# Transformer block with linear attention, rotary softmax attention and low-rank GELU feed-forward

A Trainium2 kernel in raw Bass, and a series of changes to it. Each change is traced through the code, then its result is given.

The kernel pipelines 16 batches of 256 tokens through linear attention, rotary softmax attention and a low-rank feed-forward, with each engine running its own instruction stream and semaphores carrying every cross-engine dependency. The tensor engine writes into the PSUM tiles `SC`, `FR` and `BK`; the scalar engine evaluates exponentials, GELU and rounded high parts; the vector engine takes row maxima, statistics and low parts; GpSimd and the DMA queue handle splits, rescaling and transfers. Many operands are held as a rounded high part and a residue, so a product sums high·high, high·low and low·high terms. The last batch has its own `last_step`, in which score chunks alternate between `SC[0]` and `SC[1]`. The feed-forward then runs over eight blocks of 512 tokens, with `s_p_ev`, `s_gelu`, `s_h_mm`, `s_u2_mm` and `s_y3` counting its stages.

## The inputs

The reference program's inputs, by name, type and shape:

~~~text
x: float32 [16, 256, 256]
ctx_1024: float32 [16, 256, 256]
itok_BxSx2_0_63: int32 [16, 256, 2]
L0_attn_qkv_weight: float32 [768, 256]
L0_attn_proj_weight: float32 [256, 256]
L0_attn_proj_bias: float32 [256]
L0_xattn_Wq: float32 [256, 256]
L0_xattn_Wk: float32 [256, 256]
L0_xattn_Wv: float32 [256, 256]
L0_xattn_Wo: float32 [256, 256]
L0_xattn_bo: float32 [256]
L0_ffn_U1: float32 [256, 64]
L0_ffn_V1: float32 [64, 1024]
L0_ffn_b1: float32 [1024]
L0_ffn_U2: float32 [1024, 64]
L0_ffn_V2: float32 [64, 256]
L0_ffn_b2: float32 [256]
~~~

## The kernel

This version passes the check below. Parts that the changes do not touch are left out, as marked.

~~~python
from contextlib import ExitStack
import numpy as np
import concourse.bass as bass
from concourse import mybir
F32 = mybir.dt.float32
F32R = mybir.dt.float32r
F16 = mybir.dt.float16
I32 = mybir.dt.int32
U32 = mybir.dt.uint32
ALU = mybir.AluOpType
ACT = mybir.ActivationFunctionType
AX = mybir.AxisListType
P = 128
B, T, C = 16, 256, 256
TT = T // P
CC = C // P
H1, D1 = 32, 8
G1 = P // D1
H2, D2 = 16, 16
PR = 2 * D2
TR = P // 2
SR = PR + D2
NB = 3
HEADS = [8 * c + 2 * e + 4 * s + f for c in range(CC) for e in range(2) for s in range(2) for f in range(2)]
NQ = 8
HC = 4
HP = 32
VW = P + G1
R, F = 64, 1024
FB = 512
NFB = B * T // FB
NF = F // P
SCALE = float(D2) ** -0.5
LN_EPS = 1e-5
DEN_EPS = 1e-15
MAX_UNIT = 256.0
MAX_CLAMP = 1.6e7
MAGIC = 1.5 * 2.0 ** 23
TWO_PI = 2 * np.pi
PI_A = 6.28125
PI_B = float(np.float32(np.float32((TWO_PI - PI_A) * 2 ** 20).round() / 2 ** 20))
PI_C = float(np.float32(TWO_PI - PI_A - PI_B))
HALF_PI = float(np.float32(np.pi / 2))
PI_LOW = 3.1415925
def wait(eng, sem, value):
    if not isinstance(value, int) or value > 0:
        eng.wait_ge(sem, value)
def build(nc, a):
    ctx = ExitStack()
    with ctx:
        def sb(name, shape, dt=F32):
            return ctx.enter_context(nc.sbuf_tensor(name, shape, dt))
        def pb(name, shape, dt=F32):
            return ctx.enter_context(nc.psum_tensor(name, shape, dt))
        def sem(name):
            return ctx.enter_context(nc.semaphore(name))
        def parts(name, shape):
            return sb(name + "_h", shape, F32R), sb(name + "_l", shape, F32R)
# ... lines 59 to 69 left out
        b_ff1 = sb("b_ff1", [P, NF])
        b_p1 = sb("b_p1", [P, C])
        b_o2 = sb("b_o2", [P, C])
        b_ff2 = sb("b_ff2", [P, C])
        ident = sb("ident", [P, P])
        ident16 = sb("ident16", [P, P], F16)
        vk_mask = sb("vk_mask", [P, VW])
        freq = sb("freq", [P, 1])
        minus_half = sb("minus_half", [P, TT])
        tables = sb("tables", [P, B * T])
        cos_t, sin_t = (tables[:, i * B * T // 2:(i + 1) * B * T // 2].bitcast(F16) for i in range(2))
        p_up = tables[:].bitcast(F32R)
        probs = sb("probs", [P, 4, HC, T])
        p_fm = sb("p_fm", [P, B * T], F32R)
        x2b = sb("x2b", [P, 2, TT, C])
        early = probs[:].rearrange("p s h t -> p (s h t)")
        x2b_flat = x2b[:].rearrange("p s t c -> p (s t c)")
        pos = early[:, 0:T].bitcast(I32)
        ang = early[:, T:2 * T]
        turns = early[:, 2 * T:4 * T].rearrange("p (k t) -> p k t", k=2)
        red = early[:, 4 * T:6 * T].rearrange("p (k t) -> p k t", k=2)
# ... lines 91 to 139 left out
        p_hi = sb("p_hi", [P, T], F32R)
        gel = early.rearrange("p (g t) -> p g t", t=FB)
        qf_fm = [t[:].rearrange("p c t -> p (c t)") for t in xs_fm]
        x2_blk = x_tm
        y3 = x_fm
        st3 = sb("st3", [P, 2, TT, 6])
        mv3 = sb("mv3", [P, 2, TT, 2])
        ve3 = sb("ve3", [P, 2, TT])
        nm3 = sb("nm3", [P, 2, TT])
        rs3 = sb("rs3", [P, 2, TT])
        y_out = c_fm
        SC = [pb(f"SC{i}", [P, HC, T]) for i in range(2)]
        FR = [pb(f"FR{i}", [P, 512]) for i in range(2)]
        BK = [pb(f"BK{i}", [P, 512]) for i in range(2)]
        s_stage = [sem(f"s_stage{i}") for i in range(10)]
        s_early_const = sem("s_early_const")
        s_w_rest = sem("s_w_rest")
        s_b_p1, s_b_o2, s_b_ff2 = sem("s_b_p1"), sem("s_b_o2"), sem("s_b_ff2")
        s_pos = sem("s_pos")
# ... lines 159 to 168 left out
        s_x2_in = [sem(f"s_x2_in{i}") for i in range(2)]
        s_out = [sem(f"s_out{i}") for i in range(2)]
        s_w_hi, s_w_lo, s_ff_lo = sem("s_w_hi"), sem("s_w_lo"), sem("s_ff_lo")
        s_qo_lo = sem("s_qo_lo")
        s_half, s_ones, s_v_ones = map(sem, ("s_half", "s_ones", "s_v_ones"))
        s_zeros, s_k_zeros, s_q_zeros = map(sem, ("s_zeros", "s_k_zeros", "s_q_zeros"))
        s_x_hi, s_xs, s_c_hi, s_cs = map(sem, ("s_x_hi", "s_xs", "s_c_hi", "s_cs"))
        s_lin_hi = sem("s_lin_hi")
        s_att_hi, s_att_raw = sem("s_att_hi"), sem("s_att_raw")
        s_p_up = sem("s_p_up")
        s_x1_hi, s_p_hi, s_qf_hi = sem("s_x1_hi"), sem("s_p_hi"), sem("s_qf_hi")
        s_ang, s_red = sem("s_ang"), sem("s_red")
        s_tab = sem("s_tab")
        s_q1_mm, s_kv1_mm, s_k2_mm, s_v2_mm, s_vk_mm, s_lin_mm = map(
            sem, ("s_q1_mm", "s_kv1_mm", "s_k2_mm", "s_v2_mm", "s_vk_mm", "s_lin_mm"))
        s_lint_mm, s_proj_mm, s_x1t_mm, s_q2_mm = map(sem, ("s_lint_mm", "s_proj_mm", "s_x1t_mm", "s_q2_mm"))
        s_s1_mm, s_shift_mm, s_s2_mm, s_pv_mm = map(sem, ("s_s1_mm", "s_shift_mm", "s_s2_mm", "s_pv_mm"))
        s_wo_mm, s_x2t_mm, s_p_mm = map(sem, ("s_wo_mm", "s_x2t_mm", "s_p_mm"))
        s_h_mm, s_u2_mm, s_ff_mm = map(sem, ("s_h_mm", "s_u2_mm", "s_ff_mm"))
        s_q1_ev, s_kv1_ev, s_k2_ev, s_v2_ev, s_vk_ev, s_lin_ev = map(
            sem, ("s_q1_ev", "s_kv1_ev", "s_k2_ev", "s_v2_ev", "s_vk_ev", "s_lin_ev"))
        s_lint_ev, s_proj_ev, s_x1t_ev, s_q2_ev = map(sem, ("s_lint_ev", "s_proj_ev", "s_x1t_ev", "s_q2_ev"))
        s_max, s_shift_ev, s_exp = map(sem, ("s_max", "s_shift_ev", "s_exp"))
        s_pvc_ev, s_pvd_ev = sem("s_pvc_ev"), sem("s_pvd_ev")
        s_att_ev, s_attt_ev, s_wo_ev, s_x2t_ev, s_p_ev = map(
            sem, ("s_att_ev", "s_attt_ev", "s_wo_ev", "s_x2t_ev", "s_p_ev"))
        s_gelu, s_qf_ev, s_y3 = map(sem, ("s_gelu", "s_qf_ev", "s_y3"))
        s_q_part, s_k_part = sem("s_q_part"), sem("s_k_part")
        s_q_rot, s_k_rot = sem("s_q_rot"), sem("s_k_rot")
        s_k_rope, s_q_rope = sem("s_k_rope"), sem("s_q_rope")
        s_lin_den = sem("s_lin_den")
        s_shift_part, s_shift = sem("s_shift_part"), sem("s_shift")
        s_rden2 = sem("s_rden2")
        s_st1, s_mv1, s_ve1 = sem("s_st1"), sem("s_mv1"), sem("s_ve1")
        s_st2, s_mv2, s_ve2 = sem("s_st2"), sem("s_mv2"), sem("s_ve2")
        s_st3, s_mv3, s_ve3 = sem("s_st3"), sem("s_mv3"), sem("s_ve3")
        s_rs1, s_rs2, s_rs3 = sem("s_rs1"), sem("s_rs2"), sem("s_rs3")
        s_mr1 = sem("s_mr1")
        s_xb, s_x1, s_x1b, s_x2, s_x2b, s_y = map(sem, ("s_xb", "s_x1", "s_x1b", "s_x2", "s_x2b", "s_y"))
        s_apart = sem("s_apart")
        def wait_apart(eng, sem, value):
            wait(eng, sem, value)
            eng.sem_inc(s_apart, 1)
        N_W_REST = 5
        N_K_DMA, N_Q_DMA = 4, 2
        def on(i):
            return 0 <= i < B
        LAST = B - 1
        S1_GROUPS = (0, 2, 1, 3)
        def flat(ap):
            return ap.rearrange("p a b -> p (a b)")
# ... lines 220 to 225 left out
        N_STAGED = [16, 16, 16, 16, 16, 16, 16, 16, 32, 32]
        KV1, KV1_C1, Q1, K2, V2, P1, Q2, O2, V1, DD2 = range(10)
        N_DVE_LO = 6
        SA, SB = SC
# ... lines 230 to 233 left out
        def _(sp):
            def load_x_fm(m):
                wait(sp, s_xs, m - 1)
                sp.dma_start(x_fm[:, m % 2], a["x_fm"][m]).then_inc(s_x_fm[m % 2], 16)
            def load_x_tm(m):
                wait(sp, s_proj_ev, m - 1)
                sp.dma_start(x_tm[:, m % 2], a["x_tm"][m]).then_inc(s_x_tm[m % 2], 16)
            def load_c(m):
                wait(sp, s_cs, m - 1)
                sp.dma_start(c_fm[:, m % 2], a["c_fm"][m]).then_inc(s_c_fm[m % 2], 16)
            def place_k(n):
                sp.wait_ge(s_k_rope, n + 1)
                wait(sp, s_s2_mm, NQ * (n - 2))
                for e in range(2):
                    for s in range(2):
# ... lines 249 to 253 left out
            def place_q(n):
                sp.wait_ge(s_q_rope, n + 1)
                grp = q_grp[n % NB][:].rearrange("p (c e) t -> p e c t", e=2)
                for s in range(2):
                    src, dst = TR * s + PR, TR * s
                    sp.dma_start(grp[dst:dst + PR, 1], grp[src:src + PR, 0]).then_inc(s_q_placed[n % NB], 16)
            def stage_in(k, dst, name):
                sp.dma_start(dst, a[name]).then_inc(s_stage[k], 16)
# ... lines 262 to 292 left out
            def tables_in(lo, hi, done):
                for i, dst in enumerate((cos_t, sin_t)):
                    sp.dma_start(dst[:, lo:hi], a["rope"][i].rearrange("c h f n -> (c h f) n")[:, lo:hi].unsqueeze(0)
                                 .broadcast_to([8, D2, hi - lo])).then_inc(done, 16)
            def tables_of_pair(k):
                tables_in((2 * k + 2) * T, (2 * k + 4) * T, s_tab_in[k % 2])
            tables_in(0, 2 * T, s_tab_first)
            def keep(q):
                sp.wait_ge(s_x2b, q + 1)
                sp.dma_start(a["x2"][q], x2b[:, q % 2]).then_inc(s_x2_out[q % 2], 16)
# ... lines 303 to 337 left out
            def fetch(i, h):
                sp.dma_start(x2_blk[:, h], a["x2"][bass.ds(2 * i + h, 1)].rearrange("o p t c -> (o p) t c")
                             ).then_inc(s_x2_in[h], 16)
            def ffn_block(i, more=True):
                for h in range(2):
                    if more:
                        sp.wait_ge(s_y3, 2 * i + h + 1)
                        fetch(i + 1, h)
                for h in range(2):
                    sp.wait_ge(s_y, 4 * i + 2 * h + 2)
                    sp.dma_start(a["out"][bass.ds(2 * i + h, 1)].rearrange("o p t c -> (o p) t c"),
                                 y_out[:, h]).then_inc(s_out[h], 16)
# ... lines 350 to 363 left out
        def _(pool):
# ... lines 365 to 372 left out
            def split_x(m):
                split_in(m, x_fm, xs_fm, s_x_fm, ((s_kv1_mm, 2 * m), (s_q1_mm, m)), s_x_hi, s_xs)
            def split_c(m):
                split_in(m, c_fm, cs_fm, s_c_fm, ((s_v2_mm, m), (s_k2_mm, m)), s_c_hi, s_cs)
# ... lines 377 to 415 left out
            def att_lo(p):
                pool.wait_ge(s_att_hi, p + 1)
                pool.wait_ge(s_att_raw, p + 1)
                pool.tensor_tensor(flat(att_fm[1][:]), flat(att_raw[:]), flat(att_fm[0][:]).bitcast(F32), ALU.subtract
                                   ).then_inc(s_attt_ev, 1)
# ... lines 421 to 449 left out
            def step(b):
                n, m, p, q = b + 2, b + 3, b - 1, b - 2
                if on(q):
                    norm2(q)
                if on(n):
                    rstd1(n)
                if on(m + 1):
                    split_x(m + 1)
                if on(p):
                    att_scale(p)
                if on(n):
                    rope_k(n)
                if on(p):
                    att_lo(p)
                if on(m):
                    residual_bias(m)
                if on(q):
                    keep_x2(q)
                if on(n):
                    rope_q(n)
                if on(n):
                    residual2(n)
                if on(m):
                    split_c(m)
# ... lines 474 to 482 left out
            def weights_lo(k, done):
                pool.wait_ge(s_w_hi, k + 1)
                src, hi, lo = split[k]
                pool.tensor_tensor(lo, src, hi.bitcast(F32), ALU.subtract).then_inc(done, 1)
# ... lines 487 to 493 left out
            residual_bias(1)
            pool.wait_ge(s_q_rope, 1)
            rope_k(1)
            split_c(2)
# ... lines 498 to 530 left out
        def _(act):
# ... lines 532 to 537 left out
            def weights_hi(k):
                act.wait_ge(s_stage[k], N_STAGED[k])
                src, hi, _ = split[k]
                act.activation(hi, src, ACT.Copy).then_inc(s_w_hi, 1)
# ... lines 542 to 545 left out
            act.activation(tab[:, 1], red[:, 0], ACT.Sin).then_inc(s_tab, 1)
            act.activation(tab[:, 2], red[:, 0], ACT.Sin, scale=-1.0).then_inc(s_tab, 1)
            act.wait_ge(s_ones, 1)
            def ev_q1(m):
                act.wait_ge(s_q1_mm, m + 1)
                act.activation(q1_fm[:].rearrange("p c t -> p (c t)"), BK[0][:], ACT.Relu).then_inc(s_q1_ev, 1)
            def ev_kv1(m, t, src):
                act.wait_ge(s_kv1_mm, 2 * m + t + 1)
                act.activation(kv1_tm[:, t, :, 0:P], src[:].rearrange("p (c e) -> p c e", e=P),
                               ACT.Relu).then_inc(s_kv1_ev, 1)
# ... lines 556 to 562 left out
            def ev_k2(n, src=FR[0]):
                act.wait_ge(s_k2_mm, n + 1)
                wait(act, s_k_rope, n)
                act.activation(flat(k16[:]), src[:], ACT.Copy).then_inc(s_k2_ev, 1)
            def ev_q2(n, src=FR[0]):
                act.wait_ge(s_q2_mm, n + 1)
                wait(act, s_q_rope, n)
                act.activation(flat(q16[:]), src[:], ACT.Copy).then_inc(s_q2_ev, 1)
            def ev_shift(b):
                act.wait_ge(s_shift_mm, b + 1)
                act.activation(q_grp[b % NB][TR + PR:P], shift_t16[TR + PR:P].unsqueeze(1).broadcast_to([PR, HC, T]),
                               ACT.Copy).then_inc(s_shift_ev, 1)
            def ev_lint(m, src=FR[0]):
                act.wait_ge(s_lint_mm, m + 1)
                act.activation(flat(lin_fm[0][:]), src[:], ACT.Copy).then_inc(s_lin_hi, 1)
            def norm1(n):
                act.wait_ge(s_mr1, n + 1)
                wait(act, s_x1b, n)
                for t in range(TT):
                    act.activation(x1_tm[:, t], y1[:, t], ACT.Identity, bias=mr1[:, t:t + 1],
                                   scale=rs1[:, t:t + 1]).then_inc(s_x1, 1)
            def ev_att(p):
                act.wait_ge(s_att_raw, p + 1)
                wait(act, s_wo_mm, p)
                act.activation(flat(att_fm[0][:]), flat(att_raw[:]), ACT.Copy).then_inc(s_att_hi, 1)
            def ev_x1(n, src=FR[0]):
                act.wait_ge(s_x1t_mm, n + 1)
                act.activation(flat(x1_fm[0][:]), src[:], ACT.Copy).then_inc(s_x1_hi, 1)
            def ev_x2t(q):
                act.wait_ge(s_x2t_mm, q + 1)
                act.activation(x2_fm[:].rearrange("p c t -> p (c t)"), FR[1][:], ACT.Copy).then_inc(s_x2t_ev, 1)
            def ev_p(q):
                act.wait_ge(s_p_mm, q + 1)
                wait(act, s_p_ev, q)
                act.activation(p_hi[R:P], FR[1][R:P, 0:T], ACT.Copy).then_inc(s_p_hi, 1)
                act.activation(p_fm[0:R, q * T:(q + 1) * T], FR[1][0:R, 0:T], ACT.Copy).then_inc(s_p_hi, 1)
            def exp_chunk(b, j):
                if b == 0 and j == 0:
                    act.wait_ge(s_tab_out, 16 * 8)
                    act.wait_ge(s_w_lo, N_DVE_LO)
                    act.wait_ge(s_qo_lo, 2)
                    act.wait_ge(s_ff_lo, 2)
                act.wait_ge(s_s2_mm, NQ * b + j + 1)
                wait(act, s_pv_mm, NQ * b + j - 3)
                act.activation(probs[:, j % 4], (SC[j % 2] if b == LAST else SB)[:], ACT.Exp, scale=SCALE).then_inc(s_exp, 1)
            def step(b):
                n, m, p, q = b + 2, b + 3, b - 1, b - 2
                if on(p):
                    exp_chunk(p, 7)
                if on(b):
                    ev_shift(b)
                if on(m):
                    ev_kv1(m, 0, FR[1])
                    ev_q1(m)
                if on(b):
                    exp_chunk(b, 0)
                if on(m):
                    ev_kv1(m, 1, FR[0])
                if on(b):
                    exp_chunk(b, 1)
                if on(n):
                    norm1(n)
                if on(n):
                    ev_k2(n)
                if on(b):
                    exp_chunk(b, 2)
                if on(n):
                    ev_x1(n)
                if on(b):
                    exp_chunk(b, 3)
                if on(p):
                    ev_att(p)
                if on(q):
                    ev_x2t(q)
                if on(n):
                    ev_q2(n)
                if on(q):
                    ev_p(q)
                if on(b):
                    exp_chunk(b, 4)
                if on(b):
                    exp_chunk(b, 5)
                if on(n):
                    ev_v2(n)
                if on(m):
                    ev_lint(m)
                if on(b):
                    exp_chunk(b, 6)
# ... lines 651 to 669 left out
            ev_kv1(2, 0, BK[1])
            ev_kv1(2, 1, FR[1])
            weights_hi(V1)
            ev_q1(2)
            norm1(1)
            weights_hi(DD2)
            ev_x1(1, FR[1])
            ev_q2(1)
            ev_lint(2, FR[1])
            def last_step():
                exp_chunk(LAST - 1, 7)
                ev_shift(LAST)
                exp_chunk(LAST, 0)
                exp_chunk(LAST, 1)
                ev_x2t(LAST - 2)
                exp_chunk(LAST, 2)
                exp_chunk(LAST, 3)
                ev_p(LAST - 2)
                exp_chunk(LAST, 4)
                ev_att(LAST - 1)
                exp_chunk(LAST, 5)
                exp_chunk(LAST, 6)
                exp_chunk(LAST, 7)
            for b in range(LAST):
                step(b)
            last_step()
            act.preload_act_table(ACT.Gelu_apprx_tanh)
            act.sem_inc(s_gelu, 4)
            def gelu(i, f):
                if not isinstance(i, int) or i > 0:
                    act.wait_ge(s_u2_mm, NF * i - NF + f + 1)
                act.wait_ge(s_h_mm, NF * i + f + 1)
                act.activation(gel[:, f], SC[f % 4 // 2][:].rearrange("p h t -> p (h t)")[
                    :, FB * (f % 2):FB * (f % 2) + FB], ACT.Gelu_apprx_tanh,
                    bias=b_ff1[:, f:f + 1]).then_inc(s_gelu, 1)
            def ev_qf(i):
                act.wait_ge(s_u2_mm, NF * i + NF)
                act.activation(qf_fm[0][:], FR[0][:], ACT.Copy).then_inc(s_qf_hi, 1)
            act.wait_ge(s_pv_mm, NQ * B - 2)
            for f in range(4):
                gelu(0, f)
            act.wait_ge(s_pv_mm, NQ * B)
# ... lines 712 to 732 left out
        def _(dve):
# ... lines 734 to 751 left out
            def weights_lo(k):
                dve.wait_ge(s_w_hi, k + 1)
                src, hi, lo = split[k]
                dve.tensor_tensor(lo, src, hi.bitcast(F32), ALU.subtract).then_inc(s_w_lo, 1)
# ... lines 756 to 768 left out
            def vk(n, src=FR[1]):
                dve.wait_ge(s_vk_mm, n + 1)
                dve.tensor_tensor(vk_sb[:], src[:, 0:CC * VW].rearrange("p (c e) -> p c e", c=CC),
                                  vk_mask[:].unsqueeze(1).broadcast_to([P, CC, VW]), ALU.mult).then_inc(s_vk_ev, 1)
# ... lines 773 to 787 left out
            def turn_halves(dst, src, s_rot):
                dve.stream_shuffle(dst[:].bitcast(U32), src[:].bitcast(U32), [i ^ (D2 // 4) for i in range(32)]
                                   ).then_inc(s_rot, 1)
            def k_halves(n):
                dve.wait_ge(s_k2_ev, n + 1)
                turn_halves(k_rot, k16, s_k_rot)
            def rope_k_first():
# ... lines 795 to 799 left out
                dve.wait_ge(s_k_part, 2)
                dve.tensor_tensor(k_rope[:], k_cos[:], k_sin[:], ALU.add).then_inc(s_k_rope, 1)
            def q_halves(n):
                dve.wait_ge(s_q2_ev, n + 1)
                turn_halves(rot, q16, s_q_rot)
# ... lines 805 to 812 left out
            def rope_q_sum(n):
                wait(dve, s_s2_mm, NQ * (n - 2))
                dve.wait_ge(s_q_part, 2 * n + 2)
                dve.tensor_tensor(q_grp[n % NB][:].rearrange("p (c e) t -> p e c t", e=2)[:, 0], q_cos[:], q_sin[:],
                                  ALU.add).then_inc(s_q_rope, 1)
            def lint(n, src=FR[0]):
                dve.wait_ge(s_lin_hi, n + 1)
                dve.tensor_tensor(flat(lin_fm[1][:]), src[:], flat(lin_fm[0][:]).bitcast(F32), ALU.subtract
                                  ).then_inc(s_lint_ev, 1)
            def add1(n, src=FR[1]):
                dve.wait_ge(s_proj_mm, n + 1)
                dve.wait_ge(s_xb, n + 1)
                wait(dve, s_x1, 2 * n)
                dve.tensor_tensor(y1[:], src[:].rearrange("p (t c) -> p t c", t=TT), x_tm[:, n % 2], ALU.add
                                  ).then_inc(s_proj_ev, 1)
# ... lines 828 to 835 left out
            def stats1(n):
                stats(y1, (s_proj_ev, n + 1), st1, s_st1, mv1, s_mv1, 2 * n)
                dve.tensor_scalar(ve1[:], mv1[:, :, 1], LN_EPS, None, ALU.add).then_inc(s_ve1, 1)
                dve.tensor_scalar(nm1[:], mv1[:, :, 0], -1.0, None, ALU.mult).then_inc(s_ve1, 1)
            def ev_x1(n, src=FR[0]):
                dve.wait_ge(s_x1_hi, n + 1)
                dve.tensor_tensor(flat(x1_fm[1][:]), src[:], flat(x1_fm[0][:]).bitcast(F32), ALU.subtract
                                  ).then_inc(s_x1t_ev, 1)
            def ev_p(p):
                dve.wait_ge(s_p_hi, 2 * p + 2)
                dve.tensor_tensor(p_fm[R:P, p * T:(p + 1) * T], FR[1][R:P, 0:T], p_hi[R:P].bitcast(F32),
                                  ALU.subtract).then_inc(s_p_ev, 1)
            def row_max(b, c, src=SA):
                t, q = c % TT, S1_GROUPS[c // TT]
                dve.wait_ge(s_s1_mm, NQ * b + c + 1)
                dve.tensor_reduce(nmax[:, t, :, 2 * q:2 * q + 2], src[:].rearrange("p (s f) t -> p s f t", s=2),
                                  AX.X, ALU.max, negate=True).then_inc(s_max, 1)
            def shift(b):
                dve.wait_ge(s_max, NQ * b + NQ)
# ... lines 855 to 860 left out
                dve.scalar_tensor_tensor(out[:, :, 7], out[:, :, 6], -MAX_UNIT, src,
                                         ALU.mult, ALU.add).then_inc(s_shift, 1)
            def ev_shift(b):
                dve.wait_ge(s_shift_mm, b + 1)
                dve.tensor_copy(q_grp[b % NB][PR:2 * PR], shift_t16[PR:2 * PR].unsqueeze(1).broadcast_to([PR, HC, T])
                                ).then_inc(s_shift_ev, 1)
            def turn_pv(b, half):
                dve.wait_ge(s_pv_mm, NQ * b + NQ // 2 * (half + 1))
                dve.transpose(o_tok[:, 2 * half:2 * half + 2].rearrange("p q b r -> p (q b r)"), BK[half][:]
                              ).then_inc((s_pvc_ev, s_pvd_ev)[half], 1)
            def att_norm(p):
                dve.wait_ge(s_pvc_ev, p + 1)
                dve.wait_ge(s_pvd_ev, p + 1)
                dve.reciprocal(rden2[:], o_tok[:, :, :, D2]).then_inc(s_rden2, 1)
            def att_turn(p):
                dve.wait_ge(s_att_ev, 2 * p + 2)
                wait(dve, s_attt_ev, p)
                dve.transpose(flat(att_raw[:]), flat(lin_tm[:])).then_inc(s_att_raw, 1)
            def raise_p(i):
                if i == 0:
                    dve.wait_ge(s_q_rope, B)
                    dve.wait_ge(s_k_rope, B)
                dve.wait_ge(s_p_ev, 2 * i + 2)
                dve.tensor_copy(p_up[R:P, i * FB:(i + 1) * FB], p_fm[0:R, i * FB:(i + 1) * FB]).then_inc(s_p_up, 1)
            def add2(p, src=BK[1]):
                dve.wait_ge(s_wo_mm, p + 1)
                dve.wait_ge(s_x1b, p + 1)
                wait(dve, s_x2, 2 * p)
                dve.tensor_tensor(y2[:], src[:].rearrange("p (t c) -> p t c", t=TT), x1b[:, p % NB], ALU.add
                                  ).then_inc(s_wo_ev, 1)
            def stats2(p):
                stats(y2, (s_wo_ev, p + 1), st2, s_st2, mv2, s_mv2, 2 * p)
                dve.tensor_scalar(ve2[:], mv2[:, :, 1], LN_EPS, None, ALU.add).then_inc(s_ve2, 1)
                dve.tensor_scalar(nm2[:], mv2[:, :, 0], -1.0, None, ALU.mult).then_inc(s_ve2, 1)
            def step(b):
                n1, n, m, p, q = b + 1, b + 2, b + 3, b - 1, b - 2
                if on(n):
                    add1(n)
                if on(b):
                    ev_shift(b)
                if on(n1):
                    row_max(n1, 0)
                if on(q):
                    stats2(q)
                if on(n1):
                    row_max(n1, 1)
                if on(n):
                    stats1(n)
                if on(p):
                    turn_pv(p, 1)
                if on(n1):
                    row_max(n1, 2)
                if on(p):
                    att_norm(p)
                if on(n1):
                    row_max(n1, 3)
                if on(n):
                    k_halves(n)
                if on(p):
                    att_turn(p)
                if on(n):
                    ev_x1(n)
                if on(m):
                    vk(m)
                if on(n1):
                    row_max(n1, 4)
                if on(n):
                    q_halves(n)
                if on(q):
                    ev_p(q)
                if on(p):
                    add2(p)
                if on(n1):
                    row_max(n1, 5)
                if on(b):
                    turn_pv(b, 0)
                if on(m):
                    lin(m)
                if on(n1):
                    row_max(n1, 6)
                if on(m):
                    lint(m)
                if on(n1):
                    row_max(n1, 7)
                    shift(n1)
# ... lines 946 to 974 left out
            row_max(0, 6)
            row_max(0, 7, SB)
            shift(0)
            for b in range(LAST):
                step(b)
            ev_shift(LAST)
            stats2(LAST - 2)
            turn_pv(LAST - 1, 1)
            att_norm(LAST - 1)
            raise_p(0)
            raise_p(1)
            att_turn(LAST - 1)
            raise_p(2)
            raise_p(3)
            ev_p(LAST - 2)
            raise_p(4)
            turn_pv(LAST, 0)
            raise_p(5)
            raise_p(6)
            add2(LAST - 1, FR[0])
            turn_pv(LAST, 1)
            att_norm(LAST)
            stats2(LAST - 1)
            att_turn(LAST)
            ev_p(LAST - 1)
            add2(LAST)
            stats2(LAST)
            def ffn_block(i):
                dve.wait_ge(s_qf_hi, i + 1)
                dve.tensor_tensor(qf_fm[1][:], FR[0][:], qf_fm[0][:].bitcast(F32), ALU.subtract
                                  ).then_inc(s_qf_ev, 1)
                for h in range(2):
                    dve.wait_ge(s_ff_mm, 2 * i + h + 1)
                    dve.wait_ge(s_x2_in[h], 16 * (i + 1))
                    if not isinstance(i, int) or i > 0:
                        dve.wait_ge(s_y, 4 * i - 2 + 2 * h)
                    dve.tensor_tensor(y3[:, h], BK[h][:].rearrange("p (t c) -> p t c", t=TT), x2_blk[:, h], ALU.add
                                      ).then_inc(s_y3, 1)
                for h in range(2):
                    stats(y3[:, h], (s_y3, 2 * i + h + 1), st3[:, h], s_st3, mv3[:, h], s_mv3, 4 * i + 2 * h)
                    dve.tensor_scalar(ve3[:, h], mv3[:, h, :, 1], LN_EPS, None, ALU.add).then_inc(s_ve3, 1)
                    dve.tensor_scalar(nm3[:, h], mv3[:, h, :, 0], -1.0, None, ALU.mult).then_inc(s_ve3, 1)
            ffn_block(0)
            ev_p(LAST)
            raise_p(NFB - 1)
            with dve.Fori(1, NFB) as i:
                ffn_block(i)
        @block.tensor
        def _(pe):
            def product(out, lhs, rhs, chunks=range(CC)):
                for c in chunks:
                    for k, (i, j) in enumerate(((0, 0), (0, 1), (1, 0))):
                        mm = pe.matmul(out, lhs(i, c), rhs(j, c), start=(c + k == 0), stop=(c + k == CC + 1))
                return mm
# ... lines 1029 to 1033 left out
            def q1(m):
                if m >= 3:
                    pe.wait_ge(s_v2_ev, m - 1)
                feature_major(BK[0], w_q1, 0, xs_fm).then_inc(s_q1_mm, 1)
# ... lines 1038 to 1044 left out
            def kv1_first():
                pe.wait_ge(s_xs, 1)
                for c in range(CC):
                    pe.wait_ge(s_w_lo, KV1 + c + 1)
                    for t in range(TT):
                        mm = product((FR[1], FR[0])[t][:], lambda i, c: xs_fm[i][:, c, t * P:(t + 1) * P],
                                     lambda i, c: w_kv1[i][:, c], chunks=(c,))
                        if c == CC - 1:
                            mm.then_inc(s_kv1_mm, 1)
            def project(dst, src, w, t):
                return product(dst[:, t * C:(t + 1) * C], lambda i, c: src[i][:, c, t * P:(t + 1) * P],
                               lambda i, c: w[i][:, c])
# ... lines 1057 to 1061 left out
            def v2(n, out=BK[0]):
                if n >= 2:
                    pe.wait_ge(s_pvc_ev, n - 1)
                for t in range(TT):
                    mm = project(out, cs_fm, w_v2, t)
                mm.then_inc(s_v2_mm, 1)
            def vk(m, out=FR[1]):
                pe.wait_ge(s_kv1_ev, 2 * m + 2)
                for c in range(CC):
                    for t in range(TT):
                        mm = pe.matmul(out[:, c * VW:(c + 1) * VW], kv1_tm[:, t, c, 0:P], kv1_tm[:, t, CC + c],
                                       start=(t == 0), stop=(t == TT - 1))
                mm.then_inc(s_vk_mm, 1)
            def lin(m, t, out):
                if t == 0:
# ... lines 1077 to 1080 left out
                elif m >= 5:
                    pe.wait_ge(s_p_ev, m - 4)
                for c in range(CC):
                    mm = pe.matmul(out[:, c * VW:(c + 1) * VW], q1_fm[:, c, t * P:(t + 1) * P], vk_sb[:, c],
                                   start=True, stop=True)
                mm.then_inc(s_lin_mm, 1)
            def turn(dst, src, done):
                for c in range(CC):
                    for t in range(TT):
                        mm = pe.transpose(dst[:, c * T + t * P:c * T + (t + 1) * P], src[:, t, c * P:(c + 1) * P],
                                          ident[:])
                mm.then_inc(done, 1)
            def lin_t(m, out=FR[0]):
                pe.wait_ge(s_lin_ev, 2 * m + 2)
                turn(out, lin_tm, s_lint_mm)
            def proj1(m, out=FR[1]):
                pe.wait_ge(s_lint_ev, m + 1)
                for t in range(TT):
                    mm = project(out, lin_fm, w_p1, t)
                mm.then_inc(s_proj_mm, 1)
            def x1_t(n, out=FR[0]):
                pe.wait_ge(s_x1, 2 * n + 2)
                if n >= 2:
                    pe.wait_ge(s_k2_ev, n + 1)
                turn(out, x1_tm, s_x1t_mm)
            def q2(n, out=FR[0]):
                pe.wait_ge(s_x1t_ev, n + 1)
                feature_major(out, w_q2, 0, x1_fm).then_inc(s_q2_mm, 1)
            def scores1(n, c):
# ... lines 1110 to 1113 left out
                if c == 0:
                    pe.wait_ge(s_k_placed[n % NB][0], 16 * N_K_DMA * (n // NB + 1))
                    pe.wait_ge(s_q_rope, n + 1)
                if c == HC:
                    pe.wait_ge(s_k_placed[n % NB][1], 16 * N_K_DMA * (n // NB + 1))
                    pe.wait_ge(s_q_placed[n % NB], 16 * N_Q_DMA * (n // NB + 1))
                wait(pe, s_max, NQ * n + c if n > 0 else c - 1)
                for s in range(2):
                    rows = slice(TR * s, TR * s + SR)
                    mm = pe.matmul(out[:, 2 * s:2 * s + 2].rearrange("p h t -> p (h t)"),
                                   q_grp[n % NB][rows, q, t * P:(t + 1) * P],
                                   k_blk[n % NB][rows, q].rearrange("p f t -> p (f t)"), start=True, stop=True)
                mm.then_inc(s_s1_mm, 1)
            def shift_t(b):
                if b == 0:
# ... lines 1129 to 1135 left out
                for t in range(TT):
                    mm = pe.transpose(shift_t16[:, t * P:(t + 1) * P], shift16[:, t], ident16[:])
                mm.then_inc(s_shift_mm, 1)
            def scores2(b, j):
                q, t = j // 2, j % 2
# ... lines 1141 to 1143 left out
                if b < LAST:
                    wait(pe, s_exp, NQ * b + j)
                elif j > 0:
                    pe.wait_ge(s_exp, NQ * b + j - 1)
                for f in range(2):
                    for s in range(2):
                        rows = slice(TR * s, TR * (s + 1))
                        mm = pe.matmul(out[:, 2 * s + f], k_blk[b % NB][rows, q, f, t * P:(t + 1) * P],
                                       q_grp[b % NB][rows, q], start=True, stop=True)
                mm.then_inc(s_s2_mm, 1)
            def pv(b, j):
                q, t = j // 2, j % 2
                pe.wait_ge(s_exp, NQ * b + j + 1)
                if j == 0:
                    pe.wait_ge(s_v2_ev, min(b + 2, B))
                    if on(b + 3):
                        pe.wait_ge(s_q1_ev, b + 4)
                    if b == LAST:
                        pe.wait_ge(s_pvc_ev, b)
                if j == 4 and b < LAST:
                    wait(pe, s_wo_ev, b)
                elif j == 4:
                    pe.wait_ge(s_pvd_ev, b)
                for k in range(HC):
                    mm = pe.matmul(BK[q // 2][HP * k:HP * (k + 1), (q % 2) * T:(q % 2 + 1) * T],
                                   v_aug[b % NB][:, t, HC * q + k], probs[:, j % 4, k],
                                   start=(t == 0), stop=(t == TT - 1))
                mm.then_inc(s_pv_mm, 1)
            def wo(p, out=BK[1]):
                if p == 0:
# ... lines 1174 to 1178 left out
            def x2_t(q):
                pe.wait_ge(s_x2, 2 * q + 2)
                if on(q + 5):
                    pe.wait_ge(s_vk_ev, q + 6)
                elif q + 5 == B:
                    pe.wait_ge(s_proj_ev, B)
                else:
                    pe.wait_ge(s_p_ev, q)
                turn(FR[1], x2_tm, s_x2t_mm)
            def p_ff(q):
                pe.wait_ge(s_x2t_ev, q + 1)
                for c in range(CC):
                    mm = pe.matmul(FR[1][:, 0:T], w_u1[:, c], x2_fm[:, c], start=(c == 0), stop=(c == CC - 1))
                mm.then_inc(s_p_mm, 1)
# ... lines 1193 to 1319 left out
            proj1(2)
            def last_step():
                scores2(LAST - 1, 7)
                shift_t(LAST)
                scores2(LAST, 0)
                scores2(LAST, 1)
                pv(LAST - 1, 6)
                pv(LAST - 1, 7)
                scores2(LAST, 2)
                x2_t(LAST - 2)
                scores2(LAST, 3)
                pv(LAST, 0)
                pv(LAST, 1)
                p_ff(LAST - 2)
                scores2(LAST, 4)
                scores2(LAST, 5)
                pv(LAST, 2)
                pv(LAST, 3)
                scores2(LAST, 6)
                scores2(LAST, 7)
                pv(LAST, 4)
                pv(LAST, 5)
                wo(LAST - 1, FR[0])
            for b in range(LAST):
                step(b)
            last_step()
            pe.wait_ge(s_ff_lo, 2)
            def h_ff4(i, half):
                tok = bass.ds(i * FB, FB)
                fs = range(4 * half, 4 * half + 4)
                out = [SC[f % 4 // 2][:].rearrange("p h t -> p (h t)")[:, FB * (f % 2):FB * (f % 2) + FB] for f in fs]
                for k, f in enumerate(fs):
                    wait_apart(pe, s_gelu, NF * i + f + 1)
                    pe.matmul(out[k], w_v1[0][:, f * P:(f + 1) * P], p_fm[:, tok], start=True, stop=False)
                if half == 0:
                    wait_apart(pe, s_p_up, i + 1)
                for k, f in enumerate(fs):
                    rows = slice(R * (k % 2), R * (k % 2) + R)
                    pe.matmul(out[k], w_v1[1][rows, f * P:(f + 1) * P], (p_fm, p_up)[k % 2][rows, tok],
                              start=False, stop=True).then_inc(s_h_mm, 1)
            def u2_ff4(i, half):
                if half == 0 and isinstance(i, int) and i == 0:
                    pe.wait_ge(s_wo_ev, LAST)
                elif half == 0:
                    pe.wait_ge(s_qf_ev, i)
                for f in range(4 * half, 4 * half + 4):
                    wait_apart(pe, s_gelu, NF * i + f + 5)
                    pe.matmul(FR[0][R * (f % 2):R * (f % 2) + R, :], w_u2[:, f], gel[:, f],
                              start=(f < 2), stop=(f >= NF - 2)).then_inc(s_u2_mm, 1)
            def v2_ff(i):
                pe.wait_ge(s_qf_ev, i + 1)
                for h in range(2):
                    if not isinstance(i, int) or i > 0:
                        pe.wait_ge(s_y3, 2 * i + h - 1)
                    else:
                        pe.wait_ge((s_pvc_ev, s_wo_ev)[h], B)
                    for t in range(TT):
                        tok = slice((2 * h + t) * P, (2 * h + t + 1) * P)
                        for k, (a_, b_) in enumerate(((0, 0), (0, 1), (1, 0))):
                            mm = pe.matmul(BK[h][:, t * C:(t + 1) * C], qf_fm[a_][:, tok], w_d2[b_][:],
                                           start=(k == 0), stop=(k == 2))
                    mm.then_inc(s_ff_mm, 1)
            def ffn_block(i):
                pe.wait_ge(s_p_ev, 2 * i + 2)
                h_ff4(i, 0)
                u2_ff4(i - 1, 1)
                h_ff4(i, 1)
                v2_ff(i - 1)
                u2_ff4(i, 0)
            pe.wait_ge(s_p_ev, 2)
            pe.wait_ge(s_exp, NQ * B - 1)
            pv(LAST, 6)
            pv(LAST, 7)
            h_ff4(0, 0)
            h_ff4(0, 1)
            x2_t(LAST - 1)
            u2_ff4(0, 0)
            p_ff(LAST - 1)
            wo(LAST)
            pe.wait_ge(s_p_ev, 4)
            h_ff4(1, 0)
            u2_ff4(0, 1)
            h_ff4(1, 1)
            v2_ff(0)
            x2_t(LAST)
            u2_ff4(1, 0)
            p_ff(LAST)
            for i in range(2, NFB):
                ffn_block(i)
            u2_ff4(NFB - 1, 1)
            v2_ff(NFB - 1)
def kernel(**inputs):
    import concourse.bacc as bacc
    from concourse.bass_utils import run_bass_kernel_spmd
    def chunks(w):
        return np.ascontiguousarray(w.reshape(-1, P, w.shape[1]).transpose(1, 0, 2))
    get = {k: np.asarray(v) for k, v in inputs.items()}
# ... lines 1417 to 1427 left out
    arrays = {
# ... lines 1429 to 1451 left out
        "freq": np.tile(np.repeat(inv_freq, B), 2).reshape(P, 1).astype(np.float32),
# ... lines 1453 to 1455 left out
    aps = {k: nc.dram_tensor(f"in_{k}", v.shape, mybir.dt.from_np(v.dtype), kind="ExternalInput").ap()
           for k, v in arrays.items()}
    aps["rope"] = nc.dram_tensor("rope_tables", (2, 2, 2, 4, B * T), F16, kind="Internal").ap()
    aps["x2"] = nc.dram_tensor("x2_kept", (B, P, TT, C), F32, kind="Internal").ap()
    aps["out"] = nc.dram_tensor("out_0", (B, P, TT, C), F32, kind="ExternalOutput").ap()
# ... lines 1461 to 1465 left out
~~~

## The check

Each version is built for the chip and then run in the instruction-level simulator with its race detector on. The run must end, and the outputs must be finite and agree with the reference within bounds. A version can fail by a data race (a PSUM bank conflict among them), a semaphore race, a deadlock, NaN or inf, wrong values, a read of memory that it has not written, or a refusal by the build. The simulator fills memory that was never written with NaN and refuses most reads of bytes that still belong to an earlier tile.

## Change 1, to the kernel above

~~~diff
--- before.py
+++ after.py
@@ -1344,19 +1344,16 @@
                 step(b)
             last_step()
             pe.wait_ge(s_ff_lo, 2)
+            def h_ff(i, f):
+                wait_apart(pe, s_gelu, NF * i + f + 1)
+                out = SC[f % 4 // 2][:].rearrange("p h t -> p (h t)")[:, FB * (f % 2):FB * (f % 2) + FB]
+                for k in range(2):
+                    mm = pe.matmul(out, w_v1[k][:, f * P:(f + 1) * P], p_fm[:, bass.ds(i * FB, FB)],
+                                   start=(k == 0), stop=(k == 1))
+                mm.then_inc(s_h_mm, 1)
             def h_ff4(i, half):
-                tok = bass.ds(i * FB, FB)
-                fs = range(4 * half, 4 * half + 4)
-                out = [SC[f % 4 // 2][:].rearrange("p h t -> p (h t)")[:, FB * (f % 2):FB * (f % 2) + FB] for f in fs]
-                for k, f in enumerate(fs):
-                    wait_apart(pe, s_gelu, NF * i + f + 1)
-                    pe.matmul(out[k], w_v1[0][:, f * P:(f + 1) * P], p_fm[:, tok], start=True, stop=False)
-                if half == 0:
-                    wait_apart(pe, s_p_up, i + 1)
-                for k, f in enumerate(fs):
-                    rows = slice(R * (k % 2), R * (k % 2) + R)
-                    pe.matmul(out[k], w_v1[1][rows, f * P:(f + 1) * P], (p_fm, p_up)[k % 2][rows, tok],
-                              start=False, stop=True).then_inc(s_h_mm, 1)
+                for f in range(4 * half, 4 * half + 4):
+                    h_ff(i, f)
             def u2_ff4(i, half):
                 if half == 0 and isinstance(i, int) and i == 0:
                     pe.wait_ge(s_wo_ev, LAST)
~~~

The change replaces the body of `h_ff4` with calls to a new `h_ff`, which multiplies all partitions of `p_fm` by `w_v1[0]` and then `w_v1[1]` and no longer reads `p_up` or waits on `s_p_up`. Two things are to be checked: whether `w_v1[1]` against all 128 partitions of `p_fm` adds only the intended correction, and whether the `s_p_ev` waits cover every `p_fm` column `h_ff` reads.

The scalar engine's `ev_p` puts the rounded p in rows `0:R` of `p_fm`, and the vector engine's `ev_p` puts the residue in rows `R:P`. The product with `w_v1[0]` already ran over all 128 rows, so its two row halves serve the same weights to both parts. `weights_lo` forms `lo` as `src` minus `hi`, so each row of `w_v1[1]` is the residue of the same row. The new second matmul gives W_lo·p_hi plus W_lo·p_lo, and the extra low·low term belongs to the exact product. `k == 0` starts the 512-column bank and `k == 1` adds to it; each `f % 4` has its own bank.

`FB` is 512, two batches of 256 columns, so block `i` reads batches 2i and 2i+1. The vector `ev_p` waits for `s_p_hi` at `2 * p + 2`, both scalar writes, before its one increment of `s_p_ev`. The tensor engine waits for 2, then 4, then `2 * i + 2`, so both halves of both batches are written. `raise_p` still fills `p_up`, which nothing reads any more.

Verdict: it passes the check.

Result: the version passed the check.

## Change 2, on top of change 1

~~~diff
--- before.py
+++ after.py
@@ -76,9 +76,8 @@
         vk_mask = sb("vk_mask", [P, VW])
         freq = sb("freq", [P, 1])
         minus_half = sb("minus_half", [P, TT])
-        tables = sb("tables", [P, B * T])
-        cos_t, sin_t = (tables[:, i * B * T // 2:(i + 1) * B * T // 2].bitcast(F16) for i in range(2))
-        p_up = tables[:].bitcast(F32R)
+        cos_t = sb("cos_t", [P, B * T], F16)
+        sin_t = sb("sin_t", [P, B * T], F16)
         probs = sb("probs", [P, 4, HC, T])
         p_fm = sb("p_fm", [P, B * T], F32R)
         x2b = sb("x2b", [P, 2, TT, C])
@@ -175,7 +174,6 @@
         s_x_hi, s_xs, s_c_hi, s_cs = map(sem, ("s_x_hi", "s_xs", "s_c_hi", "s_cs"))
         s_lin_hi = sem("s_lin_hi")
         s_att_hi, s_att_raw = sem("s_att_hi"), sem("s_att_raw")
-        s_p_up = sem("s_p_up")
         s_x1_hi, s_p_hi, s_qf_hi = sem("s_x1_hi"), sem("s_p_hi"), sem("s_qf_hi")
         s_ang, s_red = sem("s_ang"), sem("s_red")
         s_tab = sem("s_tab")
@@ -876,12 +874,6 @@
                 dve.wait_ge(s_att_ev, 2 * p + 2)
                 wait(dve, s_attt_ev, p)
                 dve.transpose(flat(att_raw[:]), flat(lin_tm[:])).then_inc(s_att_raw, 1)
-            def raise_p(i):
-                if i == 0:
-                    dve.wait_ge(s_q_rope, B)
-                    dve.wait_ge(s_k_rope, B)
-                dve.wait_ge(s_p_ev, 2 * i + 2)
-                dve.tensor_copy(p_up[R:P, i * FB:(i + 1) * FB], p_fm[0:R, i * FB:(i + 1) * FB]).then_inc(s_p_up, 1)
             def add2(p, src=BK[1]):
                 dve.wait_ge(s_wo_mm, p + 1)
                 dve.wait_ge(s_x1b, p + 1)
@@ -981,16 +973,9 @@
             stats2(LAST - 2)
             turn_pv(LAST - 1, 1)
             att_norm(LAST - 1)
-            raise_p(0)
-            raise_p(1)
             att_turn(LAST - 1)
-            raise_p(2)
-            raise_p(3)
             ev_p(LAST - 2)
-            raise_p(4)
             turn_pv(LAST, 0)
-            raise_p(5)
-            raise_p(6)
             add2(LAST - 1, FR[0])
             turn_pv(LAST, 1)
             att_norm(LAST)
@@ -1016,7 +1001,6 @@
                     dve.tensor_scalar(nm3[:, h], mv3[:, h, :, 0], -1.0, None, ALU.mult).then_inc(s_ve3, 1)
             ffn_block(0)
             ev_p(LAST)
-            raise_p(NFB - 1)
             with dve.Fori(1, NFB) as i:
                 ffn_block(i)
         @block.tensor
@@ -1385,9 +1369,12 @@
                 u2_ff4(i, 0)
             pe.wait_ge(s_p_ev, 2)
             pe.wait_ge(s_exp, NQ * B - 1)
+            h_ff(0, 0)
+            h_ff(0, 1)
             pv(LAST, 6)
             pv(LAST, 7)
-            h_ff4(0, 0)
+            h_ff(0, 2)
+            h_ff(0, 3)
             h_ff4(0, 1)
             x2_t(LAST - 1)
             u2_ff4(0, 0)
@@ -1401,7 +1388,7 @@
             x2_t(LAST)
             u2_ff4(1, 0)
             p_ff(LAST)
-            for i in range(2, NFB):
+            with pe.Fori(2, NFB) as i:
                 ffn_block(i)
             u2_ff4(NFB - 1, 1)
             v2_ff(NFB - 1)
~~~

The change drops `p_up`, `raise_p` and `s_p_up`, gives `cos_t` and `sin_t` their own tiles, issues two `h_ff` calls before `pv(LAST, 6)`, and rolls the tensor engine's block loop into `pe.Fori`. Two things are to be checked: whether every `exp_chunk` read of an `SC` buffer ends before `h_ff` overwrites it, and whether waits and slices computed from the loop's `i` equal the unrolled ones.

`s_exp` rises once per `exp_chunk`, 128 times in all. Before `h_ff(0, 0)` the tensor engine waits for `NQ * B - 1`, 127, which covers every chunk through chunk 6 of `LAST`. Chunk 7 reads `SC[7 % 2]`, `SC[1]`. `h_ff(0, 0)` and `h_ff(0, 1)` write `SC[0]`, because `f % 4 // 2` is 0. `h_ff(0, 2)` and `h_ff(0, 3)` write `SC[1]` after `pv(LAST, 7)`, whose wait is 128. Chunk 7 itself needs `s_pv_mm` at only 124, reached by `pv(LAST, 3)`, so the `s_gelu` increment of 4 behind it arrives without `pv(LAST, 6)`. Every `exp_chunk` read of an `SC` buffer ends before `h_ff` overwrites it.

The loop covers `i` from 2 to 7. Inside, `u2_ff4(i - 1, 1)` skips both guards, since `half` is 1. `u2_ff4(i, 0)` takes the `elif` and waits for `s_qf_ev` at `i`; `v2_ff(i - 1)` takes the `s_y3` branch. Integers from 2 up choose those same branches. `wait` passes a non-integer value on, `bass.ds(i * FB, FB)` picks the same columns, and banks depend only on `f` and `h`.

Verdict: it passes the check.

Result: the version passed the check.

## Change 3, on top of change 2

~~~diff
--- before.py
+++ after.py
@@ -602,7 +602,7 @@
                     act.wait_ge(s_ff_lo, 2)
                 act.wait_ge(s_s2_mm, NQ * b + j + 1)
                 wait(act, s_pv_mm, NQ * b + j - 3)
-                act.activation(probs[:, j % 4], (SC[j % 2] if b == LAST else SB)[:], ACT.Exp, scale=SCALE).then_inc(s_exp, 1)
+                act.activation(probs[:, j % 4], SB[:], ACT.Exp, scale=SCALE).then_inc(s_exp, 1)
             def step(b):
                 n, m, p, q = b + 2, b + 3, b - 1, b - 2
                 if on(p):
@@ -626,10 +626,10 @@
                     exp_chunk(b, 2)
                 if on(n):
                     ev_x1(n)
-                if on(b):
-                    exp_chunk(b, 3)
                 if on(p):
                     ev_att(p)
+                if on(b):
+                    exp_chunk(b, 3)
                 if on(q):
                     ev_x2t(q)
                 if on(n):
@@ -674,30 +674,14 @@
             ev_x1(1, FR[1])
             ev_q2(1)
             ev_lint(2, FR[1])
-            def last_step():
-                exp_chunk(LAST - 1, 7)
-                ev_shift(LAST)
-                exp_chunk(LAST, 0)
-                exp_chunk(LAST, 1)
-                ev_x2t(LAST - 2)
-                exp_chunk(LAST, 2)
-                exp_chunk(LAST, 3)
-                ev_p(LAST - 2)
-                exp_chunk(LAST, 4)
-                ev_att(LAST - 1)
-                exp_chunk(LAST, 5)
-                exp_chunk(LAST, 6)
-                exp_chunk(LAST, 7)
-            for b in range(LAST):
+            for b in range(B):
                 step(b)
-            last_step()
-            act.preload_act_table(ACT.Gelu_apprx_tanh)
+            exp_chunk(LAST, 7)
             act.sem_inc(s_gelu, 4)
             def gelu(i, f):
-                if not isinstance(i, int) or i > 0:
-                    act.wait_ge(s_u2_mm, NF * i - NF + f + 1)
+                wait(act, s_u2_mm, NF * i + f + 1)
                 act.wait_ge(s_h_mm, NF * i + f + 1)
-                act.activation(gel[:, f], SC[f % 4 // 2][:].rearrange("p h t -> p (h t)")[
+                act.activation(gel[:, f % 4], SC[f % 4 // 2][:].rearrange("p h t -> p (h t)")[
                     :, FB * (f % 2):FB * (f % 2) + FB], ACT.Gelu_apprx_tanh,
                     bias=b_ff1[:, f:f + 1]).then_inc(s_gelu, 1)
             def ev_qf(i):
~~~

On the scalar engine, the change makes `exp_chunk` always read `SB`, moves `ev_att`, replaces `last_step` with `step`, drops the table preload, and alters `gelu`'s `s_u2_mm` wait and `gel` slot. Two things are to be checked: whether `u2_ff4` can raise `s_u2_mm` to `NF * i + f + 1` before that `gelu` runs, and whether `scores2` leaves every chunk of `LAST` in `SB`.

`act.sem_inc(s_gelu, 4)` leaves `s_gelu` at 4, and the fifth increment is `gelu(0, 0)`. That call now waits for `s_u2_mm` at 1, whose first increment comes from `u2_ff4(0, 0)`, which waits for `s_gelu` at 5. Each needs the other, so the wait can never be met. `u2_ff4` also reads `gel[:, f]` up to 7 while `gelu` writes only slots 0 to 3. Both faults lie in the feed-forward, behind the last batch's exponentials on the scalar engine's FIFO queue.

`scores2` is untouched. The version it starts from reads chunk `j` of `LAST` from `SC[j % 2]`, so chunk 0 lies in `SC[0]` and chunk 1 in `SC[1]`. `scores2(LAST, 1)` waits for `s_exp` at `NQ * b + j - 1`, 120, which `exp_chunk(LAST - 1, 7)` supplies. `exp_chunk(LAST, 0)` waits for `s_s2_mm` at 121 and `s_pv_mm` at 117, and now reads `SB`, `SC[1]`. Neither waits for the other, so the tensor engine may write chunk 1 into the `SC[1]` banks while the scalar engine reads them. The Trainium skill's PSUM page calls such same-bank, same-quadrant access a collision, with wrong data.

Verdict: it fails with a data race.

Result: the version failed with a data race.

~~~text
PsumBankConflict: PSUM bank conflict (core 0): Activation READ(SC1) and the earlier PE WRITE(SC1) both use PSUM bank 2, partitions 0-31, and nothing orders them: the earlier instruction is PE instruction #2907 and engine Activation is only synchronized with PE instructions through #2904. Two engines may not access one 2048-byte PSUM bank within the same 32-partition quadrant at the same time, reads included and whether or not their bytes overlap (here partitions 0-127 on PE and 0-127 on Activation): the bank is one single-ported RAM per partition and the hardware does not arbitrate. On trn2 the NEFF runs to completion and NRT reports TRAINIUM_NC_ERROR_TYPE_PSUM_COLLISION (NRT_EXEC_COMPLETED_WITH_ERR, code 1004), a colliding read can return corrupted data and a colliding Activation or DVE write is mostly dropped; measured for every pairing of a PE write, an Activation read or write and a DVE read or write in one block, clean across quadrants and across banks. Order the two with a semaphore wait, or put them on different banks. (neuron-cc's scheduler fences such pairs, in a pass concourse does not run; Tile serializes the accesses to each PSUM bank.)
[cut]
~~~
